# A change to a kernel

A Trainium2 kernel in raw Bass. Each change is traced through the code before it is run; then its result is given, and at the end why.

## The inputs

From the reference program:

~~~python
kernel_name = 'mk_xattn_ffn_d1_seqx_r4_a789c2'
~~~

The reference program's inputs, by name, type and shape:

~~~text
x: float32 [4, 512, 256]
ctx_1024: float32 [4, 512, 256]
L0_xattn_Wq: float32 [256, 256]
L0_xattn_bq: float32 [256]
L0_xattn_Wo: float32 [256, 256]
L0_xattn_bo: float32 [256]
L0_ffn_gate_w: float32 [8, 256]
L0_ffn_gate_b: float32 [8]
L0_ffn_w1: float32 [8, 256, 352]
L0_ffn_b1: float32 [8, 352]
L0_ffn_w3: float32 [8, 256, 352]
L0_ffn_b3: float32 [8, 352]
L0_ffn_w2: float32 [8, 352, 256]
L0_ffn_b2: float32 [8, 256]
L0_ffn_sw1: float32 [256, 352]
L0_ffn_sb1: float32 [352]
L0_ffn_sw3: float32 [256, 352]
L0_ffn_sb3: float32 [352]
L0_ffn_sw2: float32 [352, 256]
L0_ffn_sb2: float32 [256]
~~~

## The kernel

This version passes the check below. Parts that the changes do not touch are left out, as marked.

~~~python
from contextlib import ExitStack
import concourse.bass as bass
from concourse import mybir
ALU = mybir.AluOpType
ACT = mybir.ActivationFunctionType
AX_X = mybir.AxisListType.X
F32 = mybir.dt.float32
BF16 = mybir.dt.bfloat16
I32 = mybir.dt.int32
P = 128
EPS = 1e-5
TOP_K = 2
BF16_PAIR_OF_ONES = (1.0 + 127 / 2 ** 16)
def xattn_moe_kernel(nc, x, ctx_in, wq, bq, wo, bo, gate_wt, gate_b, w1, b1, w3, b3, w2, b2,
                     sw1, sb1, sw3, sb3, sw2, sb2, out):
    B, S, D = x.shape
    T = B * S
    NT = T // P
    TB = S // P
    DK = 16
    H = D // DK
    GH = 4
    NG = H // GH
    KC = D // P
    E, _, F = w1.shape
    FC = -(-F // P)
    FL = F - (FC - 1) * P
    MAX_BLOCKS = (T * TOP_K + E * (P - 1)) // P
    REG = T + P
    SPARE = E * REG
    SB = B - 2
    SPARE_BLOCKS = MAX_BLOCKS - T * TOP_K // P
    assert S == 512 and D == 256 and H == 16 and FL % 32 == 0 and FL < P
    SCALE = float(DK) ** -0.5
    x_v = x.rearrange("b (j p) d -> b p j d", p=P)
    ctx_v = ctx_in.rearrange("b (j p) d -> b p j d", p=P)
    out_v = out.rearrange("b (j p) d -> (b j) p d", p=P)
    q_dram = nc.dram_tensor("q_parts", (B, 3 * NG, DK, GH * S), BF16).ap()
    k_dram = nc.dram_tensor("k_parts", (B, 3 * NG, DK, GH * S), BF16).ap()
    xs_dram = nc.dram_tensor("slot_rows", (SPARE + SPARE_BLOCKS * P, D), F32).ap()
    os_dram = nc.dram_tensor("block_results", (MAX_BLOCKS * P, D), F32).ap()
    with ExitStack() as stack:
        def sb(name, shape, dt=F32):
            return stack.enter_context(nc.sbuf_tensor(name, shape, dt))
        def sem(name):
            return stack.enter_context(nc.semaphore(name))
# ... lines 47 to 70 left out
        sw2_sb = sb("sw2_sb", [P, FC, D])
        sb13_sb = sb("sb13_sb", [P, FC, 2])
        gw_sb = sb("gw_sb", [P, KC, E])
        gb_sb = sb("gb_sb", [P, E])
        W13_N, W2_N, B13_N = E * KC * 2 * F, E * FC * D, E * 2 * F
        QK_N, V_N, PR_N, VG_N = NG * GH * S // 2, NT * D, 8 * S, 2 * TB * GH * 32
# ... lines 77 to 89 left out
        PB = [("cst", 2 * TB * D), ("xT", KC * S), ("cT", KC * S), ("kf", KC * S), ("qf", KC * S),
              ("qparts", 3 * KC * S // 2), ("kparts", 3 * KC * S // 2)]
        FB = [("x2T", KC * T), ("sa", 2 * S), ("sz", 2 * S), ("shT", FC * S),
              ("xb", 2 * D), ("eo", 2 * D), ("xbT", 2 * D)]
        EB = [("eh", 2 * F), ("ehT", 2 * FC * P)]
        assert sum(n for _, n in EB) <= KC * SB * S
        work = sb("work", [P, max(sum(n for _, n in PB), sum(n for _, n in FB))])
        def carve(parts):
            at, got = 0, {}
            for name, n in parts:
                got[name] = work[:, at:at + n]
                at += n
            return got
# ... lines 103 to 110 left out
        x2T = fb["x2T"].rearrange("p (b k s) -> p b k s", b=B, k=KC)
        sh_a = fb["sa"].rearrange("p (r s) -> p r s", r=2)
        sh_z = fb["sz"].rearrange("p (r s) -> p r s", r=2)
        sh_hT = fb["shT"].rearrange("p (c s) -> p c s", c=FC)
        xb = fb["xb"].rearrange("p (r d) -> p r d", r=2)
        xbT = fb["xbT"].rearrange("p (r k s) -> p r k s", r=2, k=KC)
# ... lines 117 to 134 left out
        ones_b = sb("ones_b", [P, P], BF16)
        cum = sb("cum", [P, NT + 1, E])
        iota_e = sb("iota_e", [P, E])
        iota_n = sb("iota_n", [P, MAX_BLOCKS])
# ... lines 139 to 144 left out
        blkrow = sb("blkrow", [P, MAX_BLOCKS], I32)
        fill = sb("fill", [P, E], I32)
        cmpc = sb("cmpc", [P, E, NT])
        nblk = sb("nblk", [P, E])
# ... lines 149 to 157 left out
        ps = stack.enter_context(nc.psum_tensor("ps", [P, 8, 512], F32))
# ... lines 159 to 218 left out
        s_slots = sem("s_slots")
        s_fill = sem("s_fill")
        s_blk = sem("s_blk")
        s_place = sem("s_place")
        s_scat = sem("s_scat")
        s_up1 = sem("s_up1")
        s_a1 = sem("s_a1")
        s_z1 = sem("s_z1")
        s_h1 = sem("s_h1")
        s_dn1 = sem("s_dn1")
        s_y1 = sem("s_y1")
# ... lines 230 to 239 left out
        s_o = sem("s_o")
        s_oe = sem("s_oe")
        s_os = [sem(f"s_os{r}") for r in range(2)]
        s_g = [sem(f"s_g{r}") for r in range(4)]
        s_fin = sem("s_fin")
        s_out = sem("s_out")
        def loop(eng, lo, hi, body):
            with eng.Fori(lo, hi) as i:
                body(i)
        def pairs(eng, n, body):
            with eng.Fori(0, n // 2) as r:
                for par in range(2):
                    body(2 * r + par, par, r)
        SR = 7 * DK
        PRE = 2 * GH * TB + 1
        PER = NG * (GH * TB + 1)
        RING, BR, BS2, BPV = 4, 0, 4, 7
        S2_BANK = [n % 3 for n in range(GH * TB - 1)] + [1]
        def s2_before(n):
            m = n - 1
            while S2_BANK[m % (GH * TB)] != S2_BANK[n]:
                m -= 1
            return m
        def ring_base(b):
            return PRE + PER + (PER + TB) * (b - 1) if not isinstance(b, int) or b else PRE
        def step_units(g, with_wo, with_s1, with_m):
            units = []
            for t in range(TB):
                s1 = [("s1", t * TB + c) for c in range(TB)] if with_s1 else []
                m = [("m", 0)] if t == 1 and with_m else []
                units += s1[:1] + m + s1[1:]
                if g == 1 and with_wo:
                    units.append(("wo", t))
            return units
        def kinds(b, g):
            first, last = isinstance(b, int) and b == 0, isinstance(b, int) and b == B - 1
            return not first, not (last and g >= NG - 2), not (last and g == NG - 1)
        def batch_units(b):
            at, offs = 0, []
            for g in range(NG):
                offs.append(at)
                at += len(step_units(g, *kinds(b, g)))
            return offs, at
        def bank_of(b, k):
            return (ring_base(b if isinstance(b, int) and b == 0 else 1) + k) % RING
        RING_END = ring_base(B - 1) + batch_units(B - 1)[1]
        block = stack.enter_context(nc.Block())
        @block.sync
        def _(sp):
            sp.dma_start(bq_sb[:, :], bq.rearrange("(k p) -> p k", p=P)).then_inc(s_bq, 16)
            def load(b, r, n):
                if n:
                    sp.wait_ge(s_cTp, 2 * (b - 1))
                sp.dma_start(cst[:, r, :, :], ctx_v[b]).then_inc(s_c[r], 16)
# ... lines 294 to 315 left out
            for n, bias in enumerate((sb1, sb3)):
                sp.dma_start(sb13_sb[:, 0:FC - 1, n], bias[0:(FC - 1) * P].rearrange("(c p) -> p c", p=P)).then_inc(s_sw, 16)
                sp.dma_start(sb13_sb[0:FL, FC - 1, n:n + 1], bias[(FC - 1) * P:F].rearrange("(p a) -> p a", a=1)).then_inc(s_sw, 16)
            sp.dma_start(gw_sb[:, :, :], gate_wt.rearrange("(k p) e -> p k e", p=P)).then_inc(s_sw, 16)
            sp.dma_start(gb_sb[:, :], gate_b.rearrange("(a e) -> a e", a=1).to_broadcast([P, E])).then_inc(s_sw, 16)
            sp.dma_start(xs_dram[SPARE:SPARE + SPARE_BLOCKS * P, :].rearrange("(n p) d -> p n d", p=P),
                         zrow[:, :].rearrange("p (a d) -> p a d", a=1).to_broadcast([P, SPARE_BLOCKS, D])).then_inc(s_zero, 16)
            def parts_out(b, par, r):
                for ready, parts, dram, s in ((s_ks, kparts, k_dram, s_kd), (s_qs, qparts, q_dram, s_qd)):
                    sp.wait_ge(ready, b + 2)
                    sp.dma_start(dram[b].rearrange("(n g) d (h s) -> (g d h) n s", g=NG // KC, s=S),
                                 parts.rearrange("p t k s -> p (t k) s")).then_inc(s, 16)
            def stacks(b, g):
                qd, kd = (dram[b].rearrange("(t g) d s -> g t d s", g=NG)[g] for dram in (q_dram, k_dram))
                for part in range(2):
                    rows = slice(3 * DK * part, 3 * DK * (part + 1))
                    sp.dma_start(q_st[rows, g, :, :].rearrange("p h s -> p (h s)"),
                                 qd[part:part + 1].to_broadcast([3, DK, GH * S])).then_inc(s_st[g], 16)
                    sp.dma_start(k_st[rows, g, :, :].rearrange("p h s -> p (h s)"), kd).then_inc(s_st[g], 16)
                rows = slice(6 * DK, 7 * DK)
                sp.dma_start(q_st[rows, g, :, :].rearrange("p h s -> p (h s)"), qd[2]).then_inc(s_st[g], 16)
                sp.dma_start(k_st[rows, g, :, :].rearrange("p h s -> p (h s)"), kd[0]).then_inc(s_st[g], 16)
            parts_out(0, 0, 0)
            load(2, 0, 1)
# ... lines 340 to 351 left out
            def mrow(b, g, unit):
                sp.wait_ge(s_rc, RING + unit + 1)
                for part in range(2):
                    sp.dma_start(q_st[SR + part:SR + part + 1, g, :, :],
                                 mT[GH * TB * part:GH * TB * (part + 1), :]).then_inc(s_mrow[g], 16)
            mrow(0, 0, GH * TB)
            def steps(b):
                last = isinstance(b, int) and b == B - 1
                offs, _ = batch_units(b)
                for g in range(NG):
                    i = NG * b + g
                    if not (last and g == NG - 1):
                        mrow(b if g < NG - 1 else b + 1, (g + 1) % NG,
                             ring_base(b) + offs[g] + step_units(g, *kinds(b, g)).index(("m", 0)))
                    if not last:
                        sp.wait_ge(s_s2, GH * TB * (i + 1))
                        stacks(b + 1, g)
# ... lines 369 to 379 left out
            for n, bias in enumerate((b1, b3)):
                sp.dma_start(b13_sb[:, :, n * F:n * F + F],
                             bias.rearrange("(a e) f -> a e f", a=1).to_broadcast([P, E, F])).then_inc(s_ew, 16)
            sp.wait_ge(s_fill, 1)
            for e in range(E):
                behind = sp.value_load(fill[0:1, e:e + 1], min_val=0, max_val=SPARE - P)
                sp.dma_start(xs_dram[bass.ds(behind, P), :], zrow[:, :]).then_inc(s_zero, 16)
            def first_slot(n):
                return sp.value_load(blkrow[0:1, bass.ds(n, 1)], min_val=0, max_val=SPARE + (SPARE_BLOCKS - 1) * P)
            def rows_in(n, par, at):
                sp.wait_ge(s_xbp, n + 1)
                sp.dma_start(xb[:, par, :], xs_dram[bass.ds(at, P), :]).then_inc(s_xb[par], 16)
            def results_out(n, par):
                sp.wait_ge(s_oe, n + 3)
                sp.dma_start(os_dram.rearrange("(n p) d -> n p d", p=P)[n], e_o[:, par, :]).then_inc(s_os[par], 16)
            AHEAD = 4
# ... lines 396 to 401 left out
            def blocks(n, par, r):
                rows_in(n + AHEAD, par, first_slot(n + AHEAD))
                results_out(n, par)
            NP = (MAX_BLOCKS - AHEAD) // 2 * 2
# ... lines 406 to 415 left out
        def _(pool):
            chain = [0]
            def link(ins):
                chain[0] += 1
                ins.then_inc(s_pool, 1)
                pool.wait_ge(s_pool, chain[0])
# ... lines 422 to 426 left out
            for m in (ident, ident_b):
                pool.affine_select(out=m[:, :], in_=m[:, :], compare_op=ALU.not_equal, fill=1.0, base=0,
                                   pattern=[[-1, P]], channel_multiplier=1).then_inc(s_const, 1)
            pool.affine_select(out=tri[:, :], in_=tri[:, :], compare_op=ALU.is_gt, fill=0.0, base=0,
                               pattern=[[1, P]], channel_multiplier=-1).then_inc(s_const, 1)
            pool.memset(ones_b[:, :], 1.0).then_inc(s_const, 1)
# ... lines 433 to 441 left out
            def split(b):
                pool.wait_ge(s_kc, 2 * b + 1)
                pool.wait_ge(s_vp, 2 * b + 4)
                pool.tensor_tensor(kf[:, :, :], kf[:, :, :], kparts[:, 0, :, :], ALU.subtract).then_inc(s_kr, 1)
                pool.wait_ge(s_kc, 2 * b + 2)
                pool.tensor_tensor(kparts[:, 2, :, :], kf[:, :, :], kparts[:, 1, :, :], ALU.subtract).then_inc(s_ks, 1)
            for b in range(B):
                split(b)
            def v_group(b, g):
                i = NG * b + g
                if i >= 2:
                    pool.wait_ge(s_pv, TB * (i - 1) + 2)
                pool.tensor_copy(v_grp[:, g % 2, :, :, 0:DK],
                                 v_all[:, TB * b:TB * b + TB, g, :, :].rearrange("p j d h -> p j h d")).then_inc(s_vg, 1)
# ... lines 456 to 460 left out
            for b in range(B):
                pool.tensor_tensor(xres[:, TB * b:TB * b + TB, :], xres[:, TB * b:TB * b + TB, :],
                                   bo_sb[:, :].rearrange("p (a d) -> p a d", a=1).to_broadcast([P, TB, D]),
                                   ALU.add).then_inc(s_xbo, 1)
            def scale(i):
                g = i % NG
                pool.wait_ge(s_rsum, i + 1)
                if g % 2 == 0 and i >= 2:
                    pool.wait_ge(s_norm, i // 2)
                pool.tensor_tensor(tB[:, :, DK * (g % 2):DK * (g % 2) + DK], tA[:, :, 0:DK],
                                   rsum[:, :].rearrange("p (a b) -> p a b", b=1).to_broadcast([P, S // 32, DK]),
                                   ALU.mult).then_inc(s_scale, 1)
# ... lines 473 to 495 left out
        def _(act):
# ... lines 497 to 501 left out
            def rstd_guess(n, lo=0, hi=TB):
                act.wait_ge(s_var, n + 1)
                act.activation(lnv[:, lo:hi], var[:, lo:hi], ACT.Ln).then_inc(s_act, 1)
                act.wait_ge(s_act, n + 2)
                act.activation(y0[:, lo:hi], lnv[:, lo:hi], ACT.Exp, scale=-0.5).then_inc(s_y0, 1)
            def ctx_evac(b):
                act.wait_ge(s_kp, 2 * b + 2)
                for c in range(KC):
                    act.wait_ge(s_cTp, 2 * b + c + 1)
                    act.activation(cT[:, c, :], ps[:, 2 + c, :], ACT.Copy).then_inc(s_cT, 1)
            def tokens_evac(b):
                act.wait_ge(s_qp, 2 * b + 2)
                for c in range(KC):
                    act.wait_ge(s_xTp, 2 * b + c + 1)
                    act.activation(xT[:, c, :], ps[:, c, :], ACT.Copy).then_inc(s_xT, 1)
            def k_evac(b):
                act.wait_ge(s_vp, 2 * b + 2)
                act.wait_ge(s_ks, b + 1)
                for c in range(KC):
                    act.wait_ge(s_kp, 2 * b + c + 3)
                    act.activation(kf[:, c, :], ps[:, 6 + c, :], ACT.Identity, bias=bq_sb[:, c:c + 1]).then_inc(s_kf, 1)
            def q_evac(b):
                act.wait_ge(s_qs, b + 1)
                for c in range(KC):
                    act.wait_ge(s_qp, 2 * b + c + 3)
                    act.activation(qf[:, c, :], ps[:, 4 + c, :], ACT.Identity, bias=bqs_sb[:, c:c + 1],
                                   scale=SCALE).then_inc(s_qf, 1)
            def evac(b):
                tokens_evac(b)
                ctx_evac(b)
                k_evac(b)
                q_evac(b)
# ... lines 534 to 541 left out
            def exps(i):
                for t in range(TB):
                    act.wait_ge(s_pv, TB * i + t + 1)
                    for j in range(GH):
                        n = GH * t + j
                        act.wait_ge(s_s2, GH * TB * i + n + 1)
                        act.activation(probs[:, GH * (t % 2) + j, :], ps[:, BS2 + S2_BANK[n], :],
                                       ACT.Exp).then_inc(s_exp, 1)
# ... lines 550 to 552 left out
            def exps_and_guess(b):
                for g in range(NG):
                    exps(NG * b + g)
                    if g == 2:
                        rstd_guess(1 + b)
            loop(act, 1, B, exps_and_guess)
            def x2T_evac(b, bank):
                for c in range(KC):
                    act.wait_ge(s_gTp, 2 * b + c + 1)
                    act.activation(x2T[:, b, c, :], ps[:, bank + c, :], ACT.Copy).then_inc(s_gT, 1)
            def exp_logits(part, lo, hi):
                act.wait_ge(s_lsh, part + 1)
                act.activation(lex[:, lo:hi, :], lsh[:, lo:hi, :], ACT.Exp).then_inc(s_lex, 1)
            def sh_first(b, c):
                rows = P if c < FC - 1 else FL
                act.wait_ge(s_up1, FC * b + c + 1)
                act.activation(sh_a[0:rows, c % 2, :], ps[0:rows, 2 * (c % 2), :], ACT.Identity,
                               bias=sb13_sb[0:rows, c, 0:1]).then_inc(s_a1, 1)
            def sh_silu(b, c):
                rows = P if c < FC - 1 else FL
                act.wait_ge(s_z1, FC * b + c + 1)
                if c == 0:
                    act.wait_ge(s_dn1, 4 * b + 4)
                act.activation(sh_hT[0:rows, c, :], sh_z[0:rows, c % 2, :], ACT.Silu).then_inc(s_h1, 1)
            def shared(b):
                sh_first(b, 0)
                sh_first(b, 1)
                sh_silu(b, 0)
                sh_first(b, 2)
                sh_silu(b, 1)
                sh_silu(b, 2)
            exp_logits(0, 0, NT - TB)
            sh_first(0, 0)
            rstd_guess(1 + B)
            sh_first(0, 1)
            sh_silu(0, 0)
            sh_first(0, 2)
            sh_silu(0, 1)
            x2T_evac(B - 1, 4)
            sh_silu(0, 2)
            exp_logits(1, NT - TB, NT)
            for b in range(1, SB):
                shared(b)
            def x_evac(n, par):
                act.wait_ge(s_xbp, n + 3)
                act.wait_ge(s_up, n + 1)
                act.activation(xbT[:, par, :, :], ps[:, 0, 0:D].rearrange("p (k s) -> p k s", k=KC),
                               ACT.Copy).then_inc(s_xbe, 1)
            def h_make(n, par):
                act.wait_ge(s_z, n + 1)
                act.wait_ge(s_hp, n + 1)
                act.activation(e_h[:, par, :], e_z[:, par, :], ACT.Silu).then_inc(s_h, 1)
            def h_evac(n, par):
                act.wait_ge(s_hp, n + 3)
                act.wait_ge(s_o, n + 1)
                act.activation(e_hT[:, par, 0:FC - 1, :],
                               ps[:, 5, 0:(FC - 1) * P].rearrange("p (c s) -> p c s", c=FC - 1), ACT.Copy)
                act.activation(e_hT[0:FL, par, FC - 1, :], ps[0:FL, 5, (FC - 1) * P:FC * P], ACT.Copy).then_inc(s_hT, 1)
# ... lines 611 to 613 left out
            def blocks(n, par, r):
                h_evac(n, par)
                x_evac(n + 2, par)
                h_make(n + 1, 1 - par)
            NP = (MAX_BLOCKS - 2) // 2 * 2
            pairs(act, NP, blocks)
            for n in range(NP, MAX_BLOCKS):
                h_evac(n, n % 2)
                if n + 2 < MAX_BLOCKS:
                    x_evac(n + 2, n % 2)
                if n + 1 < MAX_BLOCKS:
                    h_make(n + 1, 1 - n % 2)
            for b in range(SB, B):
                shared(b)
        @block.vector
        def _(dve):
            for s, n in ((s_v, 2), (s_qs, 1), (s_rc, RING), (s_pvc, 1), (s_y1, 1), (s_upc, 2), (s_oe, 2)):
                dve.sem_inc(s, n)
            N_LN = 2 * TB + 4
            LN_X1 = 2 * NT + 8
            def norm_stats(at, tile, n=TB, first=0):
                for j in range(first, n):
                    dve.bn_stats(stats[:, at + j, :], xres[:, tile + j, :]).then_inc(s_ln, 1)
            def norm_means(at=0, n=TB):
                for j in range(at, at + n):
                    dve.bn_aggr(mv[:, j, :], stats[:, j, :]).then_inc(s_ln, 1)
            def norm_var(done, at=0, n=TB):
                dve.wait_ge(s_ln, done)
                dve.tensor_scalar_add(var[:, at:at + n], mv[:, at:at + n, 1], EPS).then_inc(s_var, 1)
            def norm_rstd(done, guess, at=0, n=TB):
                js = slice(at, at + n)
                dve.wait_ge(s_y0, guess + 1)
                dve.wait_ge(s_var, guess + 1)
                dve.tensor_tensor(newt[:, js], y0[:, js], y0[:, js], ALU.mult).then_inc(s_ln, 1)
                dve.wait_ge(s_ln, done + 1)
                dve.tensor_tensor(newt[:, js], newt[:, js], var[:, js], ALU.mult).then_inc(s_ln, 1)
                dve.wait_ge(s_ln, done + 2)
                dve.tensor_scalar(newt[:, js], newt[:, js], -0.5, 1.5, ALU.mult, ALU.add).then_inc(s_ln, 1)
                dve.wait_ge(s_ln, done + 3)
                dve.tensor_tensor(rstd[:, js], newt[:, js], y0[:, js], ALU.mult).then_inc(s_ln, 1)
            def norm_apply(done, at, tile):
                dve.wait_ge(s_ln, done)
                for j in range(TB):
                    ins = dve.tensor_scalar(xn[:, tile + j, :], xres[:, tile + j, :], mv[:, at + j, 0:1],
                                            rstd[:, at + j:at + j + 1], ALU.subtract, ALU.mult)
                ins.then_inc(s_xn, 1)
# ... lines 660 to 677 left out
            def project(b):
                dve.wait_ge(s_kf, 2 * b + 4)
                dve.wait_ge(s_kd, 16 * (b + 1))
                dve.tensor_copy(kparts[:, 0, :, :], kf[:, :, :]).then_inc(s_kc, 1)
                for half in range(2):
                    dve.wait_ge(s_vp, 2 * b + half + 3)
                    dve.tensor_copy(v_all[:, bass.ds(TB * b + 2 * half, 2), :, :, :].rearrange("p j g d h -> p (j g d h)"),
                                    ps[:, 2 + half, :]).then_inc(s_v, 1)
                c0 = 3 * b
                dve.wait_ge(s_qf, 2 * b + 4)
# ... lines 688 to 703 left out
            def scores_tile(n, bank, u, par):
                dve.wait_ge(s_rp, n + 1)
                dve.tensor_reduce(nmax[:, par, u:u + 1], ps[:, BR + bank, :], AX_X, ALU.max, negate=True).then_inc(s_rc, 1)
            def max_first(par, units_done):
                dve.wait_ge(s_rc, RING + units_done)
                dve.tensor_copy(mparts[:, 0, :], nmax[:, par, :]).then_inc(s_dve, 1)
            def max_second(par, c0):
                dve.wait_ge(s_dve, c0 + 1)
                dve.tensor_tensor(mparts[:, 1, :], nmax[:, par, :], mparts[:, 0, :], ALU.subtract).then_inc(s_mp, 1)
            def max_rows(n, bank):
                dve.wait_ge(s_rp, n + 1)
                dve.tensor_copy(mT[:, :], ps[0:2 * GH * TB, BR + bank, 0:P // 2].bitcast(BF16)).then_inc(s_rc, 1)
            def outputs_copy(i):
                dve.wait_ge(s_pv, 2 + TB * i + TB)
                if not (isinstance(i, int) and i == 0):
                    dve.wait_ge(s_scale, i)
                dve.transpose(tA[:, :, :].rearrange("p a b -> p (a b)"), ps[:, BPV, :]).then_inc(s_pvc, 1)
            def outputs_rsum(i):
                dve.wait_ge(s_pvc, i + 2)
                dve.reciprocal(rsum[:, :], tA[:, :, DK]).then_inc(s_rsum, 1)
            def outputs_back(i, g):
                if g % 2:
                    dve.wait_ge(s_scale, i + 1)
                    dve.transpose(aT[:, g // 2, :], tB[:, :, :].rearrange("p a b -> p (a b)")).then_inc(s_norm, 1)
            def normalise(i, g):
                outputs_copy(i)
                outputs_rsum(i)
                outputs_back(i, g)
            def x_one(n, bank, tile, k):
                dve.wait_ge(s_rp, n + 1)
                dve.tensor_tensor(xres[:, tile, :], ps[:, BR + bank, 0:D], xres[:, tile, :], ALU.add).then_inc(s_rc, 1)
            for n in range(2):
                for u in range(GH * TB):
# ... lines 737 to 743 left out
            STATS_AT = [0, 3, 6, 7]
# ... lines 745 to 807 left out
            def x2T_copy(b):
                for k in range(KC):
                    dve.wait_ge(s_gTp, KC * b + k + 1)
                    dve.tensor_copy(x2T[:, b, k, :], ps[:, k, :]).then_inc(s_gT, 1)
            def logits(lo, hi, bank):
                dve.wait_ge(s_gp, hi)
                dve.tensor_copy(lg[:, TB * lo:TB * hi, :],
                                ps[:, bank, 0:TB * E * (hi - lo)].rearrange("p (j e) -> p j e", e=E)).then_inc(s_gl, 1)
            def sh_product(b, c):
                n = FC * b + c
                rows = P if c < FC - 1 else FL
                dve.wait_ge(s_a1, n + 1)
                if n >= 2:
                    dve.wait_ge(s_h1, n - 1)
                dve.scalar_tensor_tensor(sh_z[0:rows, c % 2, :], ps[0:rows, 2 * (c % 2) + 1, :],
                                         sb13_sb[0:rows, c, 1:2], sh_a[0:rows, c % 2, :],
                                         ALU.add, ALU.mult).then_inc(s_z1, 1)
            def sh_add(b, half):
                tile = TB * b + 2 * half
                dve.wait_ge(s_dn1, 4 * b + 2 * half + 6)
                dve.tensor_tensor(xres[:, tile:tile + 2, :],
                                  ps[:, 6 + half, :].rearrange("p (j d) -> p j d", j=2),
                                  xres[:, tile:tile + 2, :], ALU.add).then_inc(s_y1, 1)
            def link(ins):
                c[0] += 1
                ins.then_inc(s_dve, 1)
                dve.wait_ge(s_dve, c[0])
            def over_e(v, n):
                return v.rearrange("p (j a) -> p j a", a=1).to_broadcast([P, n, E])
            def over_j(v, n):
                return v.rearrange("p (a e) -> p a e", a=1).to_broadcast([P, n, E])
            def shift_logits(lo, hi):
                n, js = hi - lo, slice(lo, hi)
                link(dve.reduce_max(rt1[:, js], lg[:, js, :], axis=AX_X))
                dve.tensor_tensor(lsh[:, js, :], lg[:, js, :], over_e(rt1[:, js], n), ALU.subtract).then_inc(s_lsh, 1)
            def choose(part, lo, hi):
# ... lines 844 to 847 left out
                link(dve.tensor_tensor(sco[:, js, :], lex[:, js, :], over_e(rt2[:, js], n), ALU.mult))
                link(dve.tensor_tensor(bia[:, js, :], sco[:, js, :], over_j(gb_sb[:, :], n), ALU.add))
                for k in range(TOP_K):
                    link(dve.reduce_max(rt1[:, js], bia[:, js, :], axis=AX_X))
# ... lines 852 to 855 left out
                    if k + 1 < TOP_K:
                        link(dve.scalar_tensor_tensor(bia[:, js, :], oneh[:, k, js, :], -3.0e38, bia[:, js, :],
                                                      ALU.mult, ALU.add))
                dve.tensor_tensor(selb[:, js, :], oneh[:, 0, js, :], oneh[:, 1, js, :], ALU.add).then_inc(s_sel, 1)
            def weights(lo, hi):
                js = slice(lo, hi)
                for k in range(TOP_K):
                    link(dve.tensor_tensor(cand[:, js, :], sco[:, js, :], oneh[:, k, js, :], ALU.mult))
                    link(dve.reduce_sum(rw[:, k, js], cand[:, js, :], axis=AX_X))
            def places():
                link(dve.scalar_tensor_tensor(shift[:, :], bend[:, 0:E], float(P), iota_r[:, :], ALU.mult, ALU.subtract))
                link(dve.tensor_tensor(cand[:, :, :], cnt[:, 0, :, :], cum[:, 0:NT, :], ALU.add))
                link(dve.tensor_tensor(cand[:, :, :], cand[:, :, :], over_j(shift[:, :], NT), ALU.add))
                for k in range(TOP_K):
                    link(dve.tensor_tensor(lsh[:, :, :], cand[:, :, :], oneh[:, k, :, :], ALU.mult))
                    link(dve.reduce_sum(slotf[:, k, :], lsh[:, :, :], axis=AX_X))
                dve.tensor_copy(place[:, :, :], slotf[:, :, :]).then_inc(s_place, 1)
            def take_counts(part, lo, hi):
                dve.wait_ge(s_cnt, part + 1)
                n = hi - lo
                dve.tensor_copy(cnt[:, :, lo:hi, :], ps[:, 7, 0:2 * n * E].rearrange(
                    "p (a j e) -> p a j e", a=2, j=n)).then_inc(s_cntc, 1)
                dve.wait_ge(s_cntc, part + 1)
            def slots(lo, hi):
                js = slice(lo, hi)
                for j in range(lo, hi):
                    link(dve.tensor_tensor(cum[:, j + 1, :], cnt[:, 1, j, :], cum[:, j, :], ALU.add))
                link(dve.tensor_tensor(cand[:, js, :], cnt[:, 0, js, :], cum[:, js, :], ALU.add))
                for k in range(TOP_K):
                    link(dve.tensor_tensor(lsh[:, js, :], cand[:, js, :], oneh[:, k, js, :], ALU.mult))
                    link(dve.reduce_sum(slotf[:, k, js], lsh[:, js, :], axis=AX_X))
                dve.tensor_copy(slot[:, :, js], slotf[:, :, js]).then_inc(s_slots, 1)
            def block_table():
                dve.tensor_copy(fill[:, :], cum[:, NT, :]).then_inc(s_fill, 1)
                link(dve.tensor_tensor(total[:, :], cum[:, NT, :], cum[:, 0, :], ALU.subtract))
                link(dve.tensor_tensor(cmpc[:, :, :],
                                       total[:, :].rearrange("p (e a) -> p e a", a=1).to_broadcast([P, E, NT]),
                                       iota_c[:, :].rearrange("p (a n) -> p a n", a=1).to_broadcast([P, E, NT]), ALU.is_gt))
                link(dve.reduce_sum(nblk[:, :], cmpc[:, :, :], axis=AX_X))
                link(dve.tensor_scalar(skip[:, :], nblk[:, :], -float(P), float(REG), ALU.mult, ALU.add))
                for e in range(E):
                    link(dve.tensor_tensor(bend[:, e + 1:e + 2], bend[:, e:e + 1], nblk[:, e:e + 1], ALU.add))
                link(dve.tensor_tensor(cmpn[:, :, :],
                                       iota_n[:, :].rearrange("p (n a) -> p n a", a=1).to_broadcast([P, MAX_BLOCKS, E]),
                                       bend[:, 1:E + 1].rearrange("p (a e) -> p a e", a=1).to_broadcast([P, MAX_BLOCKS, E]),
                                       ALU.is_ge))
                link(dve.reduce_sum(blkf[:, :], cmpn[:, :, :], axis=AX_X))
                link(dve.tensor_scalar_min(blkf[:, :], blkf[:, :], float(E - 1)))
                link(dve.tensor_copy(blk[:, :], blkf[:, :]))
                link(dve.tensor_tensor(cmpn[:, :, :], cmpn[:, :, :],
                                       skip[:, :].rearrange("p (a e) -> p a e", a=1).to_broadcast([P, MAX_BLOCKS, E]),
                                       ALU.mult))
                link(dve.reduce_sum(rowf[:, :], cmpn[:, :, :], axis=AX_X))
                link(dve.scalar_tensor_tensor(rowf[:, :], iota_n[:, :], float(P), rowf[:, :], ALU.mult, ALU.add))
                dve.tensor_copy(blkrow[:, :], rowf[:, :]).then_inc(s_blk, 1)
            steps(0)
# ... lines 912 to 919 left out
            normalise(NG * B - 1, NG - 1)
            link(dve.memset(sh_hT[96:128, FC - 1, :], 1.0))
            link(dve.memset(bend[:, 0:1], 0.0))
            link(dve.tensor_copy(cum[:, 0, :], iota_r[:, :]))
            dve.wait_ge(s_sw, 16 * 11)
            choose(0, 0, NT - TB)
            sh_product(0, 0)
            for half in range(2):
                tile = NT - TB + 2 * half
                dve.wait_ge(s_lastp, half + 1)
                dve.tensor_tensor(xres[:, tile:tile + 2, :], ps[:, 4 + half, :].rearrange("p (j d) -> p j d", j=2),
                                  xres[:, tile:tile + 2, :], ALU.add).then_inc(s_lastx, 1)
            dve.wait_ge(s_lastx, 2)
            last = LN_X1 + N_LN * (B - 1)
# ... lines 934 to 940 left out
            norm_apply(last + N_LN, 0, NT - TB)
            sh_product(0, 1)
            sh_product(0, 2)
            logits(B - 1, B, 4)
            dve.wait_ge(s_gl, 2)
            shift_logits(NT - TB, NT)
            choose(1, NT - TB, NT)
            sh_add(0, 0)
            sh_add(0, 1)
            sh_product(1, 0)
            sh_product(1, 1)
            take_counts(1, NT - TB, NT)
            slots(NT - TB, NT)
            sh_product(1, 2)
            block_table()
            sh_add(1, 0)
            sh_add(1, 1)
            weights(0, NT)
            places()
            dve.wait_ge(s_up1, FC * SB)
            link(dve.memset(e_hT[96:128, :, FC - 1, :], 1.0))
            dve.wait_ge(s_h1, FC * SB)
            A3 = c[0]
            dve.wait_ge(s_ew, 16 * (3 * E + 4))
            def blocks(n, par):
                ex = dve.value_load(blk[0:1, bass.ds(n, 1)], min_val=0, max_val=E - 1)
                dve.wait_ge(s_upa, n + 1)
                if not isinstance(n, int) or n:
                    dve.wait_ge(s_z, n)
                dve.tensor_tensor(e_a[:, :], ps[:, 1 + 2 * par, 0:F], b13_sb[:, ex, 0:F], ALU.add).then_inc(s_dve, 1)
                dve.wait_ge(s_up, n + 3)
                dve.tensor_tensor(e_c[:, :], ps[:, 2 + 2 * par, 0:F], b13_sb[:, ex, F:2 * F], ALU.add).then_inc(s_upc, 1)
                dve.wait_ge(s_dve, A3 + 1 + n)
                dve.wait_ge(s_upc, n + 3)
                dve.wait_ge(s_h, n + 1)
                dve.tensor_tensor(e_z[:, par, :], e_a[:, :], e_c[:, :], ALU.mult).then_inc(s_z, 1)
            def results(n, par, r):
                dve.wait_ge(s_o, n + 3)
                dve.wait_ge(s_os[par], 16 * r + 16)
                dve.tensor_copy(e_o[:, par, :], ps[:, 6 + par, 0:D]).then_inc(s_oe, 1)
            blocks(0, 0)
            def pair(n, par, r):
                blocks(n + 1, 1 - par)
                results(n, par, r)
            NP = (MAX_BLOCKS - 1) // 2 * 2
# ... lines 986 to 990 left out
            A4 = A3 + MAX_BLOCKS
            def combine(j):
                dve.wait_ge(s_g[j % 4], 32 * (j // 4) + 32)
                dve.scalar_tensor_tensor(xres[:, j, :], gath[:, j % 4, 0, :], rw[:, 0, j:j + 1], xres[:, j, :],
                                         ALU.mult, ALU.add).then_inc(s_dve, 1)
                dve.wait_ge(s_dve, A4 + j + 1)
                dve.scalar_tensor_tensor(xres[:, j, :], gath[:, j % 4, 1, :], rw[:, 1, j:j + 1], xres[:, j, :],
                                         ALU.mult, ALU.add).then_inc(s_fin, 1)
            product, add = sh_product, sh_add
            between = {0: [(product, SB, 0)], 2: [(product, SB, 1)], 4: [(product, SB, 2)],
                       6: [(add, SB, 0)], 7: [(add, SB, 1)],
                       8: [(product, SB + 1, 0)], 10: [(product, SB + 1, 1)], 11: [(product, SB + 1, 2)],
                       12: [(add, SB + 1, 0)], 14: [(add, SB + 1, 1)]}
            for j in range(NT):
                for step, b, part in between.get(j, []):
                    step(b, part)
                if j >= TB * SB and j % 2 == 0:
                    dve.wait_ge(s_y1, 1 + j // 2 + 1)
                combine(j)
        @block.tensor
        def _(pe):
            for s, n in ((s_kp, 2), (s_qp, 2), (s_vp, 2), (s_pv, 2), (s_dn1, 4), (s_xbp, 2),
# ... lines 1013 to 1016 left out
                def ctx_transpose():
                    pe.wait_ge(s_c[par], 16 * r + 16)
                    pe.wait_ge(s_v, 2 * b + 2)
                    for c in range(KC):
                        for j in range(TB):
                            ins = pe.transpose(ps[:, 2 + c, P * j:P * j + P], cst[:, par, j, P * c:P * c + P], ident[:, :])
                        ins.then_inc(s_cTp, 1)
                def tokens_transpose():
                    pe.wait_ge(s_xn, b + 1)
                    pe.wait_ge(s_xT, 2 * b + 2)
                    for c in range(KC):
                        for j in range(TB):
                            ins = pe.transpose(ps[:, c, P * j:P * j + P], xn_tile(b, j, c), ident[:, :])
                        ins.then_inc(s_xTp, 1)
                def k_product():
                    pe.wait_ge(s_cT, 2 * b + 4)
                    pe.wait_ge(s_kf, 2 * b + 2)
                    for c in range(KC):
                        for k in range(KC):
                            ins = pe.matmul(ps[:, 6 + c, :], wq_sb[:, k, P * c:P * c + P], cT[:, k, :],
                                            start=(k == 0), stop=(k == KC - 1))
                        ins.then_inc(s_kp, 1)
# ... lines 1039 to 1061 left out
            def xn_tile(b, j, c):
                return xn[:, TB * b + j, P * c:P * c + P]
# ... lines 1064 to 1068 left out
            def scores_for_max(n, bank, slot_, u):
                j, c = u // TB, u % TB
                pe.wait_ge(s_rc, n + 1)
                pe.matmul(ps[:, BR + bank, :], q_st[0:SR, slot_, j, P * c:P * c + P], k_st[0:SR, slot_, j, :],
                          start=True, stop=True).then_inc(s_rp, 1)
            def maxima(n, bank, i):
                pe.wait_ge(s_rc, n + 1)
                pe.wait_ge(s_mp, i + 1)
                pe.transpose(ps[0:2 * GH * TB, BR + bank, 0:P // 2].bitcast(BF16),
                             mparts[:, :, :].rearrange("p a b -> p (a b)"), ident_b[:, :]).then_inc(s_rp, 1)
            def out_projection(n, bank, j):
                pe.wait_ge(s_rc, n + 1)
                for g in range(NG // 2):
                    ins = pe.matmul(ps[:, BR + bank, 0:D], aT[:, g, P * j:P * j + P], wo_sb[:, g, :],
                                    start=(g == 0), stop=(g == NG // 2 - 1))
                ins.then_inc(s_rp, 1)
            def weighted_sum(i, g, t):
                pe.wait_ge(s_exp, 4 + GH * (TB * i + t + 1))
                if t == 0:
                    pe.wait_ge(s_pvc, i + 1)
                    pe.wait_ge(s_vg, i + 1)
                for j in range(GH):
                    ins = pe.matmul(ps[32 * j:32 * j + 32, BPV, :], v_grp[:, g % 2, t, j, :],
                                    probs[:, 4 * (t % 2) + j, :], start=(t == 0), stop=(t == TB - 1))
                ins.then_inc(s_pv, 1)
# ... lines 1094 to 1100 left out
            def router_transpose(b, bank):
                pe.wait_ge(s_xn, B + b + 1)
                pe.wait_ge(s_gT, 2 * b + 2)
                for c in range(KC):
                    for j in range(TB):
                        ins = pe.transpose(ps[:, bank + c, P * j:P * j + P], xn_tile(b, j, c), ident[:, :])
                    ins.then_inc(s_gTp, 1)
            def router_product(b, bank):
                pe.wait_ge(s_gT, 2 * b + 4)
                for j in range(TB):
                    at = E * (TB * b + j if b < B - 1 else j)
                    for k in range(KC):
                        ins = pe.matmul(ps[:, bank, at:at + E], x2T[:, b, k, P * j:P * j + P], gw_sb[:, k, :],
                                        start=(k == 0), stop=(k == KC - 1))
                ins.then_inc(s_gp, 1)
            ROUTER_AT = {(2, 2): [(router_transpose, 0, 0)],
# ... lines 1117 to 1162 left out
            pe.wait_ge(s_exp, 4 + GH * TB * NG * B)
            def counts(part, lo, hi):
                pe.wait_ge(s_sel, part + 1)
                pe.wait_ge(s_y1, 2 * part + 1)
                sel = selb[:, lo:hi, :].rearrange("p j e -> p (j e)")
                n = (hi - lo) * E
                pe.matmul(ps[:, 7, 0:n], tri[:, :], sel, start=True, stop=True)
                pe.matmul(ps[:, 7, n:2 * n], ones_b[:, :], sel, start=True, stop=True).then_inc(s_cnt, 1)
            def sh_up(b, c):
                n = FC * b + c
                rows = P if c < FC - 1 else FL
                if n >= 2:
                    pe.wait_ge(s_z1, n - 1)
                for half in range(2):
                    for k in range(KC):
                        ins = pe.matmul(ps[0:rows, 2 * (c % 2) + half, :],
                                        sw13_sb[:, k, F * half + P * c:F * half + P * c + rows],
                                        x2T[:, b, k, :], start=(k == 0), stop=(k == KC - 1))
                ins.then_inc(s_up1, 1)
            def sh_down(b):
                pe.wait_ge(s_h1, FC * b + FC)
                pe.wait_ge(s_y1, 2 * b + 1)
                for j in range(TB):
                    for c in range(FC):
                        rows = P if c < FC - 1 else FL + 1
                        ins = pe.matmul(ps[:, 6 + j // 2, D * (j % 2):D * (j % 2) + D], sh_hT[0:rows, c, P * j:P * j + P],
                                        sw2_sb[0:rows, c, :], start=(c == 0), stop=(c == FC - 1))
                    ins.then_inc(s_dn1, 1)
            sh_up(0, 0)
            pe.wait_ge(s_norm, NG // 2 * B)
            for j in range(TB):
# ... lines 1194 to 1199 left out
            pe.wait_ge(s_pvc, 1 + NG * B)
            counts(0, 0, NT - TB)
            sh_up(0, 1)
            sh_up(0, 2)
            pe.wait_ge(s_lastx, 2)
            router_transpose(B - 1, 4)
            router_product(B - 1, 4)
            pe.wait_ge(s_cntc, 1)
            sh_down(0)
            sh_up(1, 0)
            sh_up(1, 1)
            counts(1, NT - TB, NT)
            sh_up(1, 2)
            pe.wait_ge(s_cntc, 2)
            sh_down(1)
            pe.wait_ge(s_ew, 16 * (3 * E + 4))
            pe.wait_ge(s_blk, 1)
            pe.wait_ge(s_gl, 2)
            pe.wait_ge(s_y1, 1 + 2 * SB)
            pe.wait_ge(s_z1, FC * SB)
            def expert_of(n):
                return pe.value_load(blk[0:1, bass.ds(n, 1)], min_val=0, max_val=E - 1)
            def x_transpose(n, par, r):
                pe.wait_ge(s_xb[par], 16 * r + 16)
                pe.wait_ge(s_xbe, n + 1)
                for k in range(KC):
                    ins = pe.transpose(ps[:, 0, P * k:P * k + P], xb[:, par, P * k:P * k + P], ident[:, :])
                ins.then_inc(s_xbp, 1)
            def up(n, par, half, ex):
                if half == 0:
                    pe.wait_ge(s_xbe, n + 2)
                    pe.wait_ge(s_upc, n + 1)
                for k in range(KC):
                    ins = pe.matmul(ps[:, 1 + 2 * par + half, 0:F], xbT[:, par, k, :],
                                    w13_sb[:, ex, k, F * half:F * half + F], start=(k == 0), stop=(k == KC - 1))
                ins.then_inc((s_upa, s_up)[half], 1)
            def h_transpose(n, par):
                pe.wait_ge(s_h, n + 3)
                pe.wait_ge(s_hT, n + 1)
                for c in range(FC):
                    rows = P if c < FC - 1 else FL
                    ins = pe.transpose(ps[0:rows, 5, P * c:P * c + P], e_h[:, par, P * c:P * c + rows], ident[:, :])
                ins.then_inc(s_hp, 1)
            def down(n, par, ex):
                pe.wait_ge(s_hT, n + 2)
                pe.wait_ge(s_oe, n + 1)
                for c in range(FC):
                    rows = P if c < FC - 1 else FL + 1
                    ins = pe.matmul(ps[:, 6 + par, 0:D], e_hT[0:rows, par, c, :], w2_sb[0:rows, ex, c, :],
                                    start=(c == 0), stop=(c == FC - 1))
                ins.then_inc(s_o, 1)
            def step(n, par, r):
                if not isinstance(n, int) or n + 1 < MAX_BLOCKS:
                    ex_next = expert_of(n + 1)
                    up(n + 1, 1 - par, 0, ex_next)
                h_transpose(n, par)
                if not isinstance(n, int) or n + 2 < MAX_BLOCKS:
                    x_transpose(n + 2, par, r + 1)
                if not isinstance(n, int) or n + 1 < MAX_BLOCKS:
                    up(n + 1, 1 - par, 1, ex_next)
                down(n, par, expert_of(n))
            x_transpose(0, 0, 0)
            x_transpose(1, 1, 0)
            ex_first = expert_of(0)
            up(0, 0, 0, ex_first)
            up(0, 0, 1, ex_first)
            NP = (MAX_BLOCKS - 2) // 2 * 2
            pairs(pe, NP, step)
            for n in range(NP, MAX_BLOCKS):
                step(n, n % 2, n // 2)
            pe.wait_ge(s_xbe, 1 + MAX_BLOCKS)
            pe.wait_ge(s_upc, 2 + MAX_BLOCKS)
            for b in range(SB, B):
                for c in range(FC):
                    sh_up(b, c)
                pe.wait_ge(s_oe, 2 + MAX_BLOCKS)
                sh_down(b)
_NAMES = ["x", "ctx_1024", "L0_xattn_Wq", "L0_xattn_bq", "L0_xattn_Wo", "L0_xattn_bo", "L0_ffn_gate_w",
          "L0_ffn_gate_b", "L0_ffn_w1", "L0_ffn_b1", "L0_ffn_w3", "L0_ffn_b3", "L0_ffn_w2", "L0_ffn_b2",
          "L0_ffn_sw1", "L0_ffn_sb1", "L0_ffn_sw3", "L0_ffn_sb3", "L0_ffn_sw2", "L0_ffn_sb2"]
def kernel(**inputs):
    import numpy as _np
    import concourse.bacc as _bacc
    from concourse import mybir as _mybir
    from concourse.bass_utils import run_bass_kernel_spmd as _run
    nc = _bacc.Bacc("TRN2", target_bir_lowering=False, num_devices=1)
    arrays, args = {}, []
    for name in _NAMES:
# ... lines 1288 to 1294 left out
        args.append(nc.dram_tensor(f"in_{name}", a.shape, _mybir.dt.from_np(a.dtype), kind="ExternalInput").ap())
    shape = inputs["x"].shape
    out = nc.dram_tensor("out_x", shape, _mybir.dt.float32, kind="ExternalOutput").ap()
# ... lines 1298 to 1301 left out
~~~

## The check

Each version is built for the chip and then run in the instruction-level simulator with its race detector on. The run must end, and the outputs must be finite and agree with the reference within bounds. A version can fail by a data race, a semaphore race, a deadlock, NaN or inf, wrong values, a read of memory that it has not written, or a refusal by the build. The simulator fills memory that was never written with NaN and refuses most reads of bytes that still belong to an earlier tile.

## Change 1, to the kernel above

~~~diff
--- before.py
+++ after.py
@@ -29,6 +29,7 @@
     REG = T + P
     SPARE = E * REG
     SB = B - 2
+    EARLY = 2
     SPARE_BLOCKS = MAX_BLOCKS - T * TOP_K // P
     assert S == 512 and D == 256 and H == 16 and FL % 32 == 0 and FL < P
     SCALE = float(DK) ** -0.5
@@ -566,14 +567,14 @@
             def sh_first(b, c):
                 rows = P if c < FC - 1 else FL
                 act.wait_ge(s_up1, FC * b + c + 1)
-                act.activation(sh_a[0:rows, c % 2, :], ps[0:rows, 2 * (c % 2), :], ACT.Identity,
+                act.activation(sh_a[0:rows, (FC * b + c) % 2, :], ps[0:rows, 2 * ((FC * b + c) % 2), :], ACT.Identity,
                                bias=sb13_sb[0:rows, c, 0:1]).then_inc(s_a1, 1)
             def sh_silu(b, c):
                 rows = P if c < FC - 1 else FL
                 act.wait_ge(s_z1, FC * b + c + 1)
                 if c == 0:
                     act.wait_ge(s_dn1, 4 * b + 4)
-                act.activation(sh_hT[0:rows, c, :], sh_z[0:rows, c % 2, :], ACT.Silu).then_inc(s_h1, 1)
+                act.activation(sh_hT[0:rows, c, :], sh_z[0:rows, (FC * b + c) % 2, :], ACT.Silu).then_inc(s_h1, 1)
             def shared(b):
                 sh_first(b, 0)
                 sh_first(b, 1)
@@ -593,6 +594,10 @@
             exp_logits(1, NT - TB, NT)
             for b in range(1, SB):
                 shared(b)
+            for c in range(EARLY):
+                sh_first(SB, c)
+            for c in range(EARLY):
+                sh_silu(SB, c)
             def x_evac(n, par):
                 act.wait_ge(s_xbp, n + 3)
                 act.wait_ge(s_up, n + 1)
@@ -623,7 +628,10 @@
                     x_evac(n + 2, n % 2)
                 if n + 1 < MAX_BLOCKS:
                     h_make(n + 1, 1 - n % 2)
-            for b in range(SB, B):
+            for c in range(EARLY, FC):
+                sh_first(SB, c)
+                sh_silu(SB, c)
+            for b in range(SB + 1, B):
                 shared(b)
         @block.vector
         def _(dve):
@@ -819,8 +827,8 @@
                 dve.wait_ge(s_a1, n + 1)
                 if n >= 2:
                     dve.wait_ge(s_h1, n - 1)
-                dve.scalar_tensor_tensor(sh_z[0:rows, c % 2, :], ps[0:rows, 2 * (c % 2) + 1, :],
-                                         sb13_sb[0:rows, c, 1:2], sh_a[0:rows, c % 2, :],
+                dve.scalar_tensor_tensor(sh_z[0:rows, (FC * b + c) % 2, :], ps[0:rows, 2 * (n % 2) + 1, :],
+                                         sb13_sb[0:rows, c, 1:2], sh_a[0:rows, (FC * b + c) % 2, :],
                                          ALU.add, ALU.mult).then_inc(s_z1, 1)
             def sh_add(b, half):
                 tile = TB * b + 2 * half
@@ -886,7 +894,6 @@
                     link(dve.reduce_sum(slotf[:, k, js], lsh[:, js, :], axis=AX_X))
                 dve.tensor_copy(slot[:, :, js], slotf[:, :, js]).then_inc(s_slots, 1)
             def block_table():
-                dve.tensor_copy(fill[:, :], cum[:, NT, :]).then_inc(s_fill, 1)
                 link(dve.tensor_tensor(total[:, :], cum[:, NT, :], cum[:, 0, :], ALU.subtract))
                 link(dve.tensor_tensor(cmpc[:, :, :],
                                        total[:, :].rearrange("p (e a) -> p e a", a=1).to_broadcast([P, E, NT]),
@@ -948,18 +955,21 @@
             sh_add(0, 0)
             sh_add(0, 1)
             sh_product(1, 0)
-            sh_product(1, 1)
             take_counts(1, NT - TB, NT)
             slots(NT - TB, NT)
+            dve.tensor_copy(fill[:, :], cum[:, NT, :]).then_inc(s_fill, 1)
+            sh_product(1, 1)
             sh_product(1, 2)
             block_table()
             sh_add(1, 0)
             sh_add(1, 1)
+            for ch in range(EARLY):
+                sh_product(SB, ch)
             weights(0, NT)
             places()
             dve.wait_ge(s_up1, FC * SB)
             link(dve.memset(e_hT[96:128, :, FC - 1, :], 1.0))
-            dve.wait_ge(s_h1, FC * SB)
+            dve.wait_ge(s_h1, FC * SB + EARLY)
             A3 = c[0]
             dve.wait_ge(s_ew, 16 * (3 * E + 4))
             def blocks(n, par):
@@ -997,10 +1007,9 @@
                 dve.scalar_tensor_tensor(xres[:, j, :], gath[:, j % 4, 1, :], rw[:, 1, j:j + 1], xres[:, j, :],
                                          ALU.mult, ALU.add).then_inc(s_fin, 1)
             product, add = sh_product, sh_add
-            between = {0: [(product, SB, 0)], 2: [(product, SB, 1)], 4: [(product, SB, 2)],
-                       6: [(add, SB, 0)], 7: [(add, SB, 1)],
-                       8: [(product, SB + 1, 0)], 10: [(product, SB + 1, 1)], 11: [(product, SB + 1, 2)],
-                       12: [(add, SB + 1, 0)], 14: [(add, SB + 1, 1)]}
+            between = {0: [(product, SB, EARLY)], 2: [(product, SB + 1, 0)], 4: [(add, SB, 0), (add, SB, 1)],
+                       6: [(product, SB + 1, 1)], 8: [(product, SB + 1, 2)],
+                       10: [(add, SB + 1, 0)], 11: [(add, SB + 1, 1)]}
             for j in range(NT):
                 for step, b, part in between.get(j, []):
                     step(b, part)
@@ -1175,7 +1184,7 @@
                     pe.wait_ge(s_z1, n - 1)
                 for half in range(2):
                     for k in range(KC):
-                        ins = pe.matmul(ps[0:rows, 2 * (c % 2) + half, :],
+                        ins = pe.matmul(ps[0:rows, 2 * (n % 2) + half, :],
                                         sw13_sb[:, k, F * half + P * c:F * half + P * c + rows],
                                         x2T[:, b, k, :], start=(k == 0), stop=(k == KC - 1))
                 ins.then_inc(s_up1, 1)
@@ -1207,16 +1216,18 @@
             pe.wait_ge(s_cntc, 1)
             sh_down(0)
             sh_up(1, 0)
+            counts(1, NT - TB, NT)
             sh_up(1, 1)
-            counts(1, NT - TB, NT)
             sh_up(1, 2)
             pe.wait_ge(s_cntc, 2)
             sh_down(1)
+            for c in range(EARLY):
+                sh_up(SB, c)
             pe.wait_ge(s_ew, 16 * (3 * E + 4))
             pe.wait_ge(s_blk, 1)
             pe.wait_ge(s_gl, 2)
             pe.wait_ge(s_y1, 1 + 2 * SB)
-            pe.wait_ge(s_z1, FC * SB)
+            pe.wait_ge(s_z1, FC * SB + EARLY)
             def expert_of(n):
                 return pe.value_load(blk[0:1, bass.ds(n, 1)], min_val=0, max_val=E - 1)
             def x_transpose(n, par, r):
@@ -1269,11 +1280,14 @@
                 step(n, n % 2, n // 2)
             pe.wait_ge(s_xbe, 1 + MAX_BLOCKS)
             pe.wait_ge(s_upc, 2 + MAX_BLOCKS)
-            for b in range(SB, B):
-                for c in range(FC):
-                    sh_up(b, c)
-                pe.wait_ge(s_oe, 2 + MAX_BLOCKS)
-                sh_down(b)
+            for c in range(EARLY, FC):
+                sh_up(SB, c)
+            sh_up(SB + 1, 0)
+            pe.wait_ge(s_oe, 2 + MAX_BLOCKS)
+            sh_down(SB)
+            for c in range(1, FC):
+                sh_up(SB + 1, c)
+            sh_down(SB + 1)
 _NAMES = ["x", "ctx_1024", "L0_xattn_Wq", "L0_xattn_bq", "L0_xattn_Wo", "L0_xattn_bo", "L0_ffn_gate_w",
           "L0_ffn_gate_b", "L0_ffn_w1", "L0_ffn_b1", "L0_ffn_w3", "L0_ffn_b3", "L0_ffn_w2", "L0_ffn_b2",
           "L0_ffn_sw1", "L0_ffn_sb1", "L0_ffn_sw3", "L0_ffn_sb3", "L0_ffn_sw2", "L0_ffn_sb2"]
~~~

### Trace

**Step 1. The hunks.**
- `EARLY = 2`: a new constant.
- ACT `sh_first`, `sh_silu`: slots of `sh_a`, `sh_z` and the PSUM bank go from `c % 2` to `(FC*b+c) % 2`.
- ACT: two `sh_first(SB,·)` and two `sh_silu(SB,·)` before the expert blocks; chunk 2 and batch SB+1 after.
- DVE `sh_product`: the same index change.
- DVE: the `fill` copy (`s_fill`) leaves `block_table` and follows `slots`; `sh_product(1,1)` moves after it; two `sh_product(SB,·)` are added; `s_h1` wait becomes `FC*SB+EARLY`.
- DVE `between`: new table.
- PE `sh_up`: bank by `n % 2`; `counts(1)` before `sh_up(1,1)`; two early `sh_up(SB,·)`; `s_z1` wait becomes `FC*SB+EARLY`; new tail order.

**Step 2. Numbers.** The old `between` uses parts 0 to 2, so FC = 3; `x` is float32 [4, 512, 256], so B = 4, SB = 2, NT = 16. Let n = 3b+c. Batch 2 is n = 6, 7, 8 and batch 3 is n = 9, 10, 11. The early wait values are 8.

**Step 3. Do all parties use the same bank and slot?** PE writes banks `2*(n%2)+half`, ACT reads `2*((FC*b+c)%2)`, DVE reads `2*(n%2)+1`. All agree: n = 3 uses banks 2, 3, n = 8 uses 0, 1, n = 11 uses 2, 3.

**Step 4. Is a bank rewritten before its readers finish?** `sh_up` waits `pe.wait_ge(s_z1, n - 1)`, which means product n-2 is complete. That product reads the odd bank and follows `dve.wait_ge(s_a1, n + 1)`, so ACT's read of the even bank is complete as well. With `n % 2` the previous user is exactly n-2: n = 3 waits 2, n = 6 waits 5, n = 11 waits 10. Closed, including bank collisions.

**Step 5. `sh_a` and `sh_z` reuse.** `sh_first` n writes `sh_a[n%2]` after `s_up1 >= n+1`; that matmul itself waited for product n-2, the last `sh_product` that read the slot. Product n writes `sh_z[n%2]` after `s_h1 >= n-1`, so silu n-2 has finished: n = 3 waits 2, n = 9 waits 8. The slot rule is tighter than under `c % 2`.

**Step 6. Can the moved `counts(1)` lock?** PE reaches it after `sh_up(1,0)`, which needs `s_z1 >= 2`. It waits for `s_sel >= 2` from `choose(1,...)` and `s_y1 >= 3` from the initial 1 plus `sh_add(0,0)` and `sh_add(0,1)`. All precede `sh_product(1,0)` on DVE. The adds need `s_dn1` 6 and 8, given by `sh_down(0)`, earlier on PE. DVE then runs product 3, needing `s_a1 >= 4` from `sh_first(1,0)`, whose `sh_up(1,0)` is before `counts`. `take_counts` follows. ACT's `sh_first(1,1)` is held for `sh_up(1,1)` just after `counts`; `exp_logits(1,...)` precedes it on ACT. No cycle. Bank 7 is free, since `s_y1 >= 3` covers `sh_add(0,1)`, and `sh_down(1)` sits behind `s_cntc >= 2`.

**Step 7. The rest of batch 1.** Product 4 needs `s_a1 >= 5`, `s_h1 >= 3`; product 5 needs `s_h1 >= 4`, from silu(1,0), which needs `s_z1 >= 4` and `s_dn1 >= 8`. `sh_up(1,2)` needs `s_z1 >= 4`. `sh_down(1)` gets `s_h1 = 6`, and the adds get 10 and 12. It runs through.

**Step 8. `fill` moved.** Is `cum[:, NT, :]` complete? Each `cum` add in `slots` is inside `link`, which waits on `s_dve`. The Trainium skill's VectorE page says the pipeline drain does not make a same-engine read-after-write safe; here the semaphore wait does. The copy increments `s_fill` only, so the `s_dve` count in `c[0]` is unaffected. `block_table` does not write `cum`. SP still waits `s_fill >= 1` before its `value_load`.

**Step 9. Early batch 2.** PE: n = 6 waits 5, n = 7 waits 6, products present on DVE before. ACT: firsts need `s_up1` 7 and 8. DVE product 6 needs `s_a1 >= 7`, `s_h1 >= 5`; product 7 needs 8 and 6. ACT silu(2,0) needs `s_z1 >= 7` and `s_dn1 >= 12`, so `sh_down(1)` has read `sh_hT` before it is overwritten. The input `x2T[2]` is covered by `router_product(3)`'s `s_gT >= 10`. No wait depends on an expert block.

**Step 10. Expert overlap in PSUM.** Experts use bank 0 and 1 to 4. PE's `s_z1 >= 8` covers both early pairs' readers. The skill's PSUM page makes two engines on one bank and quadrant an error; this wait is what excludes it. Bank 4 is behind `s_gl >= 2`.

**Step 11. Expert overlap in SBUF.** The assertion holds `eh`/`ehT` to `KC*SB*S`, the size of two batches of `x2T`; batch 2 begins after it. The memset of `e_hT` waits `s_up1 >= 6`, batches 0 and 1 being read by then; the later `sh_up(2,·)` read batch 2. `dve.wait_ge(s_h1, FC*SB+EARLY)` also lets silu 6 and 7 finish reading `sh_z` before expert writes. `sh_hT` chunks 0 and 1 must survive the experts. `xb`, `eo`, `xbT` are separate parts in `FB`; the lines placing `e_a`, `e_c`, `e_z`, `gath` are left out. The ones in chunk 2 already had to survive. This remains the main uncertainty.

**Step 12. The tail.** PE after `s_xbe` and `s_upc`: n = 8 (z1 ≥ 7), n = 9 (z1 ≥ 8), then `s_oe`, `sh_down(2)` with `s_h1 >= 9`, then n = 10, n = 11, `sh_down(3)`. ACT: first 8, silu 8, first 9, first 10, silu 9, first 11, silu 10, silu 11. DVE: product 8 at j = 0, product 9 at j = 2 (`s_h1 >= 8`), adds at j = 4 (`s_dn1` 14, 16), product 10 at j = 6, product 11 at j = 8 (`s_h1 >= 10`), adds at 10 and 11. Silu 9 needs `s_dn1 >= 16`, from `sh_down(2)`. `sh_up(3,1)` waits z1 ≥ 9, already given. `sh_down(3)` waits `s_y1 >= 7`, given at j = 4. No cycle.

**Step 13. Do the combines still see the shared sums?** The wait is `1 + j//2 + 1`: j = 8 needs 6 and j = 10 needs 7, with 7 issued at j = 4. j = 12 needs 8, issued at j = 10; j = 14 needs 9, issued at j = 11. Every tile's add is issued and awaited before its combine.

**Step 14. Names.** DVE's `c` is the counter list; the new loop there uses `ch`, so `c[0]` stays intact. ACT and PE have no counter list `c` in printed lines.

**Step 15. Forecast.** No fault follows from the printed lines. The riskiest new access is the early `sh_up(SB,·)` in banks 0 to 3 directly before expert transposes and products use them; `pe.wait_ge(s_z1, FC * SB + EARLY)` closes it. The residual risk is an unseen alias of `sh_hT`. A pass is expected.

Verdict before the run: it passes the check (chance of passing: 85 in 100).

### Result

The version passed the check.

## Why change 1 passed

A near version failed with a data race:

~~~text
PsumBankConflict: PSUM bank conflict (core 0): Activation READ(ps) and the earlier PE WRITE(ps) both use PSUM bank 0, partitions 0-31, and nothing orders them: the earlier instruction is PE instruction #1542 and engine Activation is only synchronized with PE instructions through #1540.
Prior Instruction I-5596 :  PE Matmult out=[dt.float32@ps_set:[[4096, 128], [1, 512]]] in=[dt.float32@work_set+3584:[[9216, 128], [1, 512]], dt.float32@sw13_sb_set+704:[[1408, 128], [1, 128]]] start_tensor_calc=False stop_tensor_calc=True tile_size=(128, 128) tile_position=(0, 0) 
[cut]
~~~

From that version to this one:

~~~diff
--- before.py
+++ after.py
@@ -568,5 +568,5 @@
                 rows = P if c < FC - 1 else FL
                 act.wait_ge(s_up1, FC * b + c + 1)
-                act.activation(sh_a[0:rows, c % 2, :], ps[0:rows, 2 * (c % 2), :], ACT.Identity,
+                act.activation(sh_a[0:rows, (FC * b + c) % 2, :], ps[0:rows, 2 * ((FC * b + c) % 2), :], ACT.Identity,
                                bias=sb13_sb[0:rows, c, 0:1]).then_inc(s_a1, 1)
             def sh_silu(b, c):
@@ -575,5 +575,5 @@
                 if c == 0:
                     act.wait_ge(s_dn1, 4 * b + 4)
-                act.activation(sh_hT[0:rows, c, :], sh_z[0:rows, c % 2, :], ACT.Silu).then_inc(s_h1, 1)
+                act.activation(sh_hT[0:rows, c, :], sh_z[0:rows, (FC * b + c) % 2, :], ACT.Silu).then_inc(s_h1, 1)
             def shared(b):
                 sh_first(b, 0)
@@ -828,6 +828,6 @@
                 if n >= 2:
                     dve.wait_ge(s_h1, n - 1)
-                dve.scalar_tensor_tensor(sh_z[0:rows, c % 2, :], ps[0:rows, 2 * (c % 2) + 1, :],
-                                         sb13_sb[0:rows, c, 1:2], sh_a[0:rows, c % 2, :],
+                dve.scalar_tensor_tensor(sh_z[0:rows, (FC * b + c) % 2, :], ps[0:rows, 2 * (n % 2) + 1, :],
+                                         sb13_sb[0:rows, c, 1:2], sh_a[0:rows, (FC * b + c) % 2, :],
                                          ALU.add, ALU.mult).then_inc(s_z1, 1)
             def sh_add(b, half):
@@ -1185,5 +1185,5 @@
                 for half in range(2):
                     for k in range(KC):
-                        ins = pe.matmul(ps[0:rows, 2 * (c % 2) + half, :],
+                        ins = pe.matmul(ps[0:rows, 2 * (n % 2) + half, :],
                                         sw13_sb[:, k, F * half + P * c:F * half + P * c + rows],
                                         x2T[:, b, k, :], start=(k == 0), stop=(k == KC - 1))
~~~

The tightest place is the new tail: `sh_up(SB + 1, 0)` is issued directly behind `sh_up(SB, 2)`, with no `sh_down` between. In `sh_up`, n = 9 waits only `pe.wait_ge(s_z1, n - 1)`, so 8: products 0 to 7. That suffices because `2 * (n % 2) + half` puts n = 8 in banks 0 and 1 and n = 9 in banks 2 and 3, whose last user in this rotation is n = 7; the expert blocks' use of those banks in between is behind `pe.wait_ge(s_upc, 2 + MAX_BLOCKS)`. Product 7 follows ACT's read through `s_a1`.

The near version used `2 * (c % 2)`. Chunks 2 and 0 then share banks 0 and 1, and product 8 is not awaited. Its message fits exactly: work offset 3584 is batch 3, k = 1 in `x2T`; `sw13_sb` offset 704 is c = 0, half 0, k = 1. PE #1542 is therefore the second matmul of `sh_up(3, 0)`, and #1540 is the last of `sh_up(2, 2)`, the one `sh_first(2, 2)` awaited. That ACT read is the other party.

In the earlier kernel `sh_down(b)` stood between batches, and its `s_h1` wait covered chunk 2's readers. The rule, no two engines unordered on one bank and quadrant, is in the message and in the Trainium skill's PSUM page.

The trace in hindsight. The forecast was right. Steps 3 and 4 decided it: every party uses the parity of n, and the wait at n covers product n-2, the bank's previous user in the rotation. Step 4's "the previous user is exactly n-2" does not hold for n = 8 and n = 9: the expert blocks use banks 0 to 4 after n = 7, and there it is the `s_xbe` and `s_upc` waits, named in step 12, that order their readers. Step 12 lists n = 9 (z1 ≥ 8) without noting that it follows n = 8 unseparated. Step 10 says "Experts use bank 0 and 1 to 4"; they also use 5, 6 and 7. Step 15's "riskiest new access", the early `sh_up(SB,·)`, is not the place that the near version broke.

Step 2 took B = 4 from the shape of `x`; the message's offset 3584 fits batch 3. Step 11 rested on left-out lines placing `e_a`, `e_c`, `e_z` and `gath`; the pass settles that doubt in the simulator only. A chip was not run.

To carry over. When a change removes the step between two batches of a two-slot PSUM rotation, check that slot parity runs on across the batch edge when the chunk count is odd, so that a wait for product n-2 still names the bank's last user.
